# A change to a kernel

A Trainium2 kernel in raw Bass for eight cores. Each change is traced through the code before it is run; then its result is given, and at the end why.

## The inputs

From the reference program:

~~~python
kernel_name = 'mk_sandwich_d1_jaxref_1024_826f98'
def setup_inputs(seed: int = 0):
    np.random.seed(seed)
    _w = jnp.asarray
    def _L0_attn_setup():
        import math
        import jax, jax.numpy as jnp
        import numpy as np
        N_HEAD = 16
        STEP_DIM = 4
        def _make_mask(T):
            m = jnp.tril(jnp.ones((T, T), dtype=jnp.float32))
            cols = jnp.arange(T)
            keep_col = cols % STEP_DIM != STEP_DIM - 1
            return m * keep_col[None, :].astype(jnp.float32)
        key = jax.random.key(seed)
        ks = jax.random.split(key, 9)
        B, T, C = (2, 2048, 1024)
        s = 1.0 / math.sqrt(C)
        return {'x': jax.random.normal(ks[0], (B, T, C), dtype=jnp.float32), 'Wq': jax.random.normal(ks[1], (C, C), dtype=jnp.float32) * s, 'bq': jnp.zeros((C,), dtype=jnp.float32), 'Wk': jax.random.normal(ks[2], (C, C), dtype=jnp.float32) * s, 'bk': jnp.zeros((C,), dtype=jnp.float32), 'Wv': jax.random.normal(ks[3], (C, C), dtype=jnp.float32) * s, 'bv': jnp.zeros((C,), dtype=jnp.float32), 'Wp': jax.random.normal(ks[4], (C, C), dtype=jnp.float32) * s, 'bp': jnp.zeros((C,), dtype=jnp.float32)}
    _L0_attn_in = _L0_attn_setup()
    def _L0_ffn_setup():
        import jax, jax.numpy as jnp
        import numpy as np
        NUM_OPS, B, T, D = (8, 8, 512, 1024)
        key = jax.random.key(seed)
        k1, k2, k3, k4 = jax.random.split(key, 4)
        x = jax.random.normal(k1, (B, T, D), dtype=jnp.float32)
        W = jax.random.normal(k2, (NUM_OPS, D, D), dtype=jnp.float32) * 0.02
        b = jnp.zeros((NUM_OPS, D), dtype=jnp.float32)
        logits = 0.001 * jax.random.normal(k3, (NUM_OPS,), dtype=jnp.float32)
        u = jax.random.uniform(k4, (NUM_OPS,), dtype=jnp.float32, minval=1e-06, maxval=1.0 - 1e-06)
        return {'x': x, 'W': W, 'b': b, 'logits': logits, 'u': u}
    _L0_ffn_in = _L0_ffn_setup()
    _d = {
        "L0_attn_x": _L0_attn_in["x"],
        "L0_attn_Wq": _L0_attn_in["Wq"],
        "L0_attn_bq": _L0_attn_in["bq"],
        "L0_attn_Wk": _L0_attn_in["Wk"],
        "L0_attn_bk": _L0_attn_in["bk"],
        "L0_attn_Wv": _L0_attn_in["Wv"],
        "L0_attn_bv": _L0_attn_in["bv"],
        "L0_attn_Wp": _L0_attn_in["Wp"],
        "L0_attn_bp": _L0_attn_in["bp"],
        "L0_ffn_W": _L0_ffn_in["W"],
        "L0_ffn_b": _L0_ffn_in["b"],
        "L0_ffn_logits": _L0_ffn_in["logits"],
        "L0_ffn_u": _L0_ffn_in["u"],
    }
    _x0 = _d["L0_attn_x"]
    _d["L0_attn_x"] = jax.random.normal(jax.random.fold_in(jax.random.key(seed), 1), (4, 4096, 1024), dtype=_x0.dtype)
    del _x0
    return _d
~~~

## The kernel

This version passes the check below. Parts that the changes do not touch are left out, as marked.

~~~python
import numpy as np
import ml_dtypes
import concourse.bass as bass
import concourse.mybir as mybir
from concourse.bass_utils import run_bass_kernel_spmd
from concourse.bass_core_rust import IndirectOffsetOnAxis
F32 = mybir.dt.float32
BF16 = mybir.dt.bfloat16
I32 = mybir.dt.int32
AF = mybir.ActivationFunctionType
ALU = mybir.AluOpType
AX = mybir.AxisListType
B, T, C, H, D = 4, 4096, 1024, 16, 64
KT = 3072
TQ = 2048
NT = 4
EPS = 1e-5
SBUF_LOW = 2176
SBUF_HIGH = 229368
LOG8 = float(np.log(8.0))
BAND = 86
N0 = [0, 84, 170, 256, 340, 426]
DIAG = [[0], [1], [2, 5], [3, 4]]
def host_masks(r):
    m = np.zeros((128, 6, BAND), dtype=np.float32)
    for j in range(6):
        key = 128 * j + np.arange(128)
        pos = 4 * (key // 3) + key % 3
        query = 2 * (N0[j] + np.arange(BAND)) + r
        m[:, j, :] = pos[:, None] <= query[None, :]
    return np.ascontiguousarray(m.reshape(128, 6 * BAND))
def steps_of(t):
    full = [[(c, 0, 512, 0)] for c in range(6 * t)]
    diag = []
    for js in DIAG:
        off, parts = 0, []
        for j in js:
            parts.append((6 * t + j, N0[j], 512 - N0[j], off))
            off += 512 - N0[j]
        diag.append(parts)
    return full + diag
STEPS = []
FIRST, LAST = [], []
# ... lines 44 to 48 left out
NP = len(STEPS) // 2
BASE = [FIRST[8 * t] for t in range(NT)]
COUNT = [LAST[8 * t + 7] + 1 - FIRST[8 * t] for t in range(NT)]
TAIL = [12, 13, 14, 15]
def masked(s):
    k, parts = STEPS[s]
    return parts[0][0] >= 6 * (k // 8)
def unit_us(u):
    return {"K": 1.32, "Q": 1.73, "V": 1.73, "N": 0.4, "C": 0.2, "O": 1.73, "F": 1.73}[u[0]]
def proj_units(n):
    q = [("Q", n, e) for e in range(8)]
    k0, k1 = [[("K", g, e) for e in range(8)] for g in (2 * n, 2 * n + 1)]
    v0, v1 = [[("V", g, sc, eh) for sc in range(3) for eh in range(2)] for g in (2 * n, 2 * n + 1)]
    k0 = k0[:3] + [("N", "Q", n, 0)] + k0[3:6] + [("N", "Q", n, 1)] + k0[6:]
    v0 = v0[:3] + [("N", "K", 2 * n, 0)] + v0[3:5] + [("N", "K", 2 * n, 1)] + v0[5:]
    v1 = v1[:2] + [("N", "K", 2 * n + 1, 0)] + v1[2:4] + [("N", "K", 2 * n + 1, 1)] + v1[4:] + [("C", n)]
    return q + k0 + v0 + k1 + v1
def lead_units():
    t = [("T", i) for i in range(10)]
    k0, k1 = [[("K", g, e) for e in range(8)] for g in (0, 1)]
    q = [("Q", 0, e) for e in range(8)]
    v = [("V", g, sc, eh) for g in (0, 1) for sc in range(3) for eh in range(2)]
    out = t[:3] + k0[:2] + t[3:4] + k0[2:4] + t[4:5] + k0[4:6] + t[5:6] + k0[6:]
    out += k1[:1] + t[6:7] + k1[1:3] + t[7:8] + k1[3:4] + [("N", "K", 0, 0)] + k1[4:5] + t[8:9] + k1[5:7] + t[9:]
    out += k1[7:] + [("N", "K", 0, 1)] + q[:4] + [("N", "K", 1, 0)] + q[4:] + [("N", "K", 1, 1)]
    out += v[:2] + [("N", "Q", 0, 0)] + v[2:5] + [("N", "Q", 0, 1)] + v[5:8] + [("C", 0)] + v[8:]
    return out
def post_units():
    o = [[("O", s, eh) for eh in range(2)] for s in range(16)]
    f = [[("F", s, eh) for eh in range(2)] for s in range(16)]
    mid = o[0] + o[1]
    for s in range(2, 12):
        mid += o[s] + f[s - 2]
    mid += f[10] + f[11]
    return mid
# ... lines 84 to 96 left out
def whole(u):
    return (u, 0, 8 if u[0] in "KQVOF" else 1)
def step_us(s):
    return sum(w for _, _, w, _ in STEPS[s][1]) / 512
# ... lines 101 to 113 left out
def token_tiles():
    def kv(g):
        return [("kv", 384 * g + 128 * i, g % 2, 128 * i) for i in range(3)]
    def qt(n):
        return [("q", 512 * n + 128 * i, 2, 128 * i) for i in range(4)]
    out = kv(0) + kv(1) + qt(0)
    for n in range(1, 4):
        out += qt(n) + kv(2 * n) + kv(2 * n + 1)
    return out
TILES = token_tiles()
Q_TILE = [6, 10, 20, 30]
KV_TILE = [0, 3, 14, 17, 24, 27, 34, 37]
def make_order():
    ln = {i: 5.0 + 2.7 * i for i in range(10)}
# ... lines 128 to 134 left out
    ln = {i: x - lead_us for i, x in ln.items()}
# ... lines 136 to 168 left out
        elif u[0] in "KQ":
# ... lines 170 to 227 left out
    act.append((-400.0, "warm", 0))
    act.append((ln[9] + 3.0, "gumbel", 0))
    dve.append((ln[9] + 12.0, "select", 0))
    dve.append((ln[39] + 4.4, "ones", 0))
    for m in range(NP):
        for a in range(2):
            x = begin[m] + 0.4 + 1.1 * a
# ... lines 235 to 267 left out
PE_Q, DVE_Q, ACT_Q, POOL_Q, SP_Q = make_order()
def numbers(queue, *kinds):
    out = {}
    for _, kind, key in queue:
        if kind in kinds:
            out[key] = len(out) + 1
    return out
UNITS = [part[0] for _, kind, part in PE_Q if kind == "unit" and part[1] == 0]
UNIT_N = {u: i + 1 for i, u in enumerate(UNITS)}
EVD_N = numbers(DVE_Q, "evict")
EVA_N = numbers(ACT_Q, "evict")
SQ_N = numbers(DVE_Q, "square")
SQUARES = list(SQ_N)
NORM_N = numbers(DVE_Q, "norm")
MASK_N = numbers(POOL_Q, "mask")
ZADD_N = numbers(DVE_Q, "zadd")
FADD_N = numbers(DVE_Q, "fadd")
BROWS = 16
def build_nc():
    nc = bass.Bass("TRN2", target_bir_lowering=False, dynamic_dma_scratch_size=2048)
    xq_d = nc.dram_tensor("xq", [TQ, C], F32, kind="ExternalInput").ap()
    xkv_d = nc.dram_tensor("xkv", [KT, C], F32, kind="ExternalInput").ap()
    wq_d = nc.dram_tensor("wq", [C, C], F32, kind="ExternalInput").ap()
    wk_d = nc.dram_tensor("wk", [C, C], F32, kind="ExternalInput").ap()
    wv_d = nc.dram_tensor("wv", [C, C], F32, kind="ExternalInput").ap()
    wp_d = nc.dram_tensor("wp", [C, C], F32, kind="ExternalInput").ap()
    bq_d = nc.dram_tensor("bq", [128, 8], F32, kind="ExternalInput").ap()
    bk_d = nc.dram_tensor("bk", [128, 8], F32, kind="ExternalInput").ap()
    bv_d = nc.dram_tensor("bv", [1, C], F32, kind="ExternalInput").ap()
    bp_d = nc.dram_tensor("bp", [1, C], F32, kind="ExternalInput").ap()
    wf_d = nc.dram_tensor("wf", [8 * C, C], F32, kind="ExternalInput").ap()
    bf_d = nc.dram_tensor("bf", [8, C], F32, kind="ExternalInput").ap()
    lu_d = nc.dram_tensor("lu", [1, 16], F32, kind="ExternalInput").ap()
    mk_d = nc.dram_tensor("mk", [128, 6 * BAND], F32, kind="ExternalInput").ap()
    out_d = nc.dram_tensor("out", [TQ, C], F32, kind="ExternalOutput").ap()
    zscr_d = nc.dram_tensor("zscr", [32, C], F32, kind="Internal").ap()
# ... lines 304 to 306 left out
    sel_c[64:128, 16:32] = 1.0
    cbf_c = nc.inline_tensor(
        np.concatenate([sel_c, np.full((128, 128), 1.0 / 16.0, dtype=ml_dtypes.bfloat16),
                        np.eye(128, dtype=ml_dtypes.bfloat16)], axis=1), name="c_bf").ap()
    cf = np.zeros((128, 24), dtype=np.float32)
    cf[:, 0:8] = 8 - np.arange(8)[None, :]
    cf[:, 8:16] = 128 * np.arange(8)[None, :] + part[:, None]
# ... lines 314 to 318 left out
    def sb(name, shape, dt):
        size = int(np.prod(shape[1:])) * (2 if dt == BF16 else 4)
        place[name] = top[0]
        top[0] += (size + 31) // 32 * 32
        assert top[0] <= SBUF_HIGH
        return nc.alloc_sbuf_tensor_at(name, shape, dt, offset=place[name])
    def over(name, shape, dt, home, skip=0):
        return nc.alloc_sbuf_tensor_at(name, shape, dt, offset=place[home] + skip)
    Ksb = sb("Ksb", [128, 8, 8, 384], BF16)
    Vsb = sb("Vsb", [128, 24, 1040], BF16)
    QY = sb("QY", [128, NT, 8, 512], BF16)
    wkb = sb("wkb", [128, 8, C], BF16)
    wqb = sb("wqb", [128, 8, C], BF16)
    wvb = sb("wvb", [128, 8, C], BF16)
    Pr = sb("Pr", [128, 4, 2, 512], BF16)
    fmA = sb("fmA", [128, 8, 384], BF16)
    fmB = sb("fmB", [128, 8, 384], BF16)
    yev = [sb(f"yev{i}", [65, C], F32) for i in range(2)]
    zb = sb("zb", [64, C], F32)
    bvb = sb("bvb", [128, C], F32)
    ksq = sb("ksq", [128, 2048], BF16)
    mk = sb("mk_sb", [128, 6, BAND], BF16)
    ln3Tb = sb("ln3Tb", [128, 8, 128], BF16)
    cbf = sb("cbf", [128, 288], BF16)
    cfs = sb("cfs", [128, 24], F32)
    bqc = sb("bqc", [128, 8], F32)
    bkc = sb("bkc", [128, 8], F32)
# ... lines 346 to 354 left out
    prodm = sb("prodm", [128, 8], BF16)
    cc = sb("cc", [128, 8], F32)
    negc = sb("negc", [128, 32], F32)
    zr = sb("zr", [128, 2, 8], F32)
    zi = sb("zi", [128, 2, 8], F32)
    lub = sb("lub", [128, 16], F32)
    gt = sb("gt", [128, 16], F32)
    gsc = sb("gsc", [128, 28], F32)
    gcol = sb("gcol", [128, 8], I32)
    gidx = sb("gidx", [128, 1], I32)
    xs_in = [over(f"xin{i}", [128, C], F32, "Vsb", 18 * 2080 + 4096 * i) for i in range(3)]
    fmQ = over("fmQ", [128, 8, 512], BF16, "Ksb", 6 * 6144)
    xs_lead = xs_in + [over(f"xq{i}", [128, C], F32, "QY", 8192 + 4096 * i) for i in range(6)] + [over("xz", [128, C], F32, "zb")]
    tok = [over(f"tok{i}", [128, C], BF16, "Ksb", 6 * 6144 + 8192 + 2048 * i) for i in range(2)]
# ... lines 369 to 381 left out
    ln3t = [ln3, over("ln3t", [128, C], BF16, "wvb", 8192)]
    fm = [fmA, fmB, fmQ]
    sps = [nc.alloc_psum_tensor(f"sps{i}", [128, 2, 512], F32) for i in range(2)]
    yab = nc.alloc_psum_tensor("yab", [128, 1024], F32)
    pjs = nc.alloc_psum_tensor("pj", [128, 2, 512], F32)
    pj = [pjs[:, i, :] for i in range(2)]
    tail_ps = [pjs[:], sps[0][:], sps[1][:], yab[:].rearrange("p (a f) -> p a f", a=2)]
    def sem(name):
        return nc.alloc_semaphore(name=name)
    s_lead = [sem(f"s_lead{i}") for i in range(10)]
# ... lines 392 to 404 left out
    s_fixed = sem("s_fixed")
# ... lines 406 to 412 left out
    s_apply = sem("s_apply")
    s_unit = sem("s_unit")
    s_evd = sem("s_evd")
# ... lines 416 to 425 left out
    s_mask = sem("s_mask")
    s_pv = sem("s_pv")
    s_ycopy = sem("s_ycopy")
    s_zrow = [sem(f"s_zrow{i}") for i in range(2)]
    s_zinv = sem("s_zinv")
    s_zout = sem("s_zout")
    s_zback = sem("s_zback")
    s_ynorm = sem("s_ynorm")
    s_res = [sem(f"s_res{i}") for i in range(4)]
    s_zadd = sem("s_zadd")
# ... lines 436 to 473 left out
    def evicted(u):
        if u[0] in "KQV":
            return (s_eva, EVA_N[u]) if u in EVA_N else (s_evd, EVD_N[u])
        if u[0] == "N":
            return s_norm, NORM_N[u]
        if u[0] == "C":
            return s_cmax, u[1] + 1
        return (s_zadd, ZADD_N[u[1:]]) if u[0] == "O" else (s_fadd, FADD_N[u[1:]])
    def fm_view(i):
        _, _, slot, col = TILES[i]
        return fm[slot][:, :, col:col + 128]
    def x_of(i):
        return xs_lead[i] if i < 10 else xs_in[i % 3]
    def turn_bank(i):
        return sps[i % 2][:, (i // 2) % 2, :].bitcast(BF16).rearrange("p (c f) -> p c f", c=8)
    def tensor_engine():
        PE = nc.tensor
        def wait_tiles(first, count):
            if first < 10:
                PE.wait_ge(s_feat, first + count)
            else:
                for i in (first + count - 2, first + count - 1):
                    PE.wait_ge(s_fm[i % 2], 16 * (i // 2 - 4))
        def turnin(i):
            PE.wait_ge(s_apply, i + 1)
            if i >= 4:
                PE.wait_ge(s_feat, i - 3)
            for c in range(8):
                mm = PE.transpose(turn_bank(i)[:, c, :], tok[i % 2][:, 128 * c:128 * c + 128], cbf[:, 160:288])
            mm.then_inc(s_turnin, 1)
        def unit(part):
# ... lines 505 to 544 left out
            elif u[0] == "O":
                _, s, eh = u
                t, j = s // 4, s % 4
                if j == 0 and eh == 0 and c0 == 0:
                    PE.wait_ge(s_ynorm, 16 * (t + 1))
                for c in range(c0, c1):
                    if s == 0 and eh == 0 and c % 4 == 0:
                        PE.wait_ge(s_w["wp", c // 4], 16)
# ... lines 553 to 563 left out
            if c1 == whole(u)[2]:
                mm.then_inc(s_unit, 1)
        def qk(m):
            for s in (2 * m, 2 * m + 1):
                k, parts = STEPS[s]
                t, hp = k // 8, k % 8
                if s == 2 * FIRST[8 * t]:
                    qk_ready(t)
                if s >= 2:
                    PE.wait_ge(s_exp, s - 1)
                for c, n0, w, off in parts:
                    g, kc = c // 3, 128 * (c % 3)
                    PE.matmul(sps[s % 2][:, 0, off:off + w], Ksb[0:64, g, hp, kc:kc + 128],
                              QY[0:64, t, hp, n0:n0 + w], start=True, stop=True, tile_position=(0, 0))
                    mm = PE.matmul(sps[s % 2][:, 1, off:off + w], Ksb[64:128, g, hp, kc:kc + 128],
                                   QY[64:128, t, hp, n0:n0 + w], start=True, stop=True, tile_position=(64, 0))
                mm.then_inc(s_qk, 1)
        def qk_ready(t):
            for u in (("K", 2 * t, 7), ("K", 2 * t + 1, 7), ("Q", t, 7)):
                ev_sem, ev_n = evicted(u)
                PE.wait_ge(ev_sem, ev_n)
        def pv(m):
            k, _ = STEPS[2 * m]
            t, hp = k // 8, k % 8
            if m == FIRST[k]:
                if hp == 0:
                    PE.wait_ge(s_evd, EVD_N["V", 2 * t + 1, 2, 1])
                if t == 3 and hp == 0:
                    PE.wait_ge(s_fixed, 4)
                if k > 0:
                    PE.wait_ge(s_ycopy, k)
            for s in (2 * m, 2 * m + 1):
                if masked(s):
                    PE.wait_ge(s_mask, MASK_N[s])
                else:
                    PE.wait_ge(s_exp, s + 1)
                _, parts = STEPS[s]
                for c, n0, w, off in parts:
                    first = s == 2 * FIRST[k]
                    final = s == 2 * LAST[k] + 1 and off + w == 428
                    for hd in range(2):
                        h = 2 * hp + hd
                        mm = PE.matmul(yab[0:65, 512 * hd + n0:512 * hd + n0 + w],
                                       Vsb[:, c, 65 * h:65 * h + 65], Pr[:, s % 4, hd, off:off + w],
                                       start=first, stop=final)
            mm.then_inc(s_pv, 1)
        def tail_begin(s, eh):
            bank = tail_ps[s - 12][:, eh, :]
            PE.matmul(bank, bsel[:], brow[0][:, 512 * eh:512 * eh + 512], start=True, stop=False)
            for c in range(7):
                PE.matmul(bank, QY[:, 3, c, 128 * (s - 12):128 * (s - 11)],
                          wpb[:, c, 512 * eh:512 * eh + 512], start=False, stop=False)
        def tail_end(s, eh):
            PE.matmul(tail_ps[s - 12][:, eh, :], QY[:, 3, 7, 128 * (s - 12):128 * (s - 11)],
                      wpb[:, 7, 512 * eh:512 * eh + 512], start=False, stop=True).then_inc(s_ot, 1)
        def tail_o(s):
            if s == 12:
                PE.wait_ge(s_brow, BROWS)
                PE.wait_ge(s_ynorm, 62)
                for u in UNITS[-2:]:
                    ev_sem, ev_n = evicted(u)
                    PE.wait_ge(ev_sem, ev_n)
            if s == 13:
                PE.wait_ge(s_exp, 2 * NP - 1)
            if s == 14:
                PE.wait_ge(s_exp, 2 * NP)
            if s == 15:
                PE.wait_ge(s_ycopy, 32)
            tail_begin(s, 0)
            if s < 15:
                tail_begin(s, 1)
            else:
                PE.wait_ge(s_ynorm, 64)
                for r in (12, 13, 14):
                    tail_end(r, 0)
                    tail_end(r, 1)
                tail_end(15, 0)
                tail_begin(15, 1)
                tail_end(15, 1)
        def tail_f(s):
            PE.wait_ge(s_turn[s % 2], 16 * (s // 2 + 1))
            for eh in range(2):
                bank = tail_ps[s - 12][:, eh, :]
                PE.matmul(bank, bsel[:], brow[1][:, 512 * eh:512 * eh + 512], start=True, stop=False)
                for c in range(8):
                    mm = PE.matmul(bank, ln3T[s % 2][:, c, :], wfb[:, c, 512 * eh:512 * eh + 512],
                                   start=False, stop=(c == 7))
                mm.then_inc(s_ft, 1)
        PE.wait_ge(s_cbf, 16)
        for _, kind, key in PE_Q:
# ... lines 654 to 658 left out
                qk(key)
            elif kind == "pv":
                pv(key)
            elif kind == "tailo":
                tail_o(key)
            else:
                tail_f(key)
    def vector_engine():
        V = nc.vector
        def stats(i):
            x, st = x_of(i), lnst[:, i % 2, :]
            if i < 10:
                V.wait_ge(s_lead[i], 16)
            else:
                V.wait_ge(s_tok[i % 3], 16 * ((i - 10) // 3 + 1))
            V.bn_stats(out=st[:, 0:6], in_=x[:, 0:512]).then_inc(s_bn, 1)
            V.bn_stats(out=st[:, 6:12], in_=x[:, 512:1024]).then_inc(s_bn, 1)
            V.wait_ge(s_bn, 2 * i + 2)
            V.bn_aggr(out=st[:, 12:14], in_=st[:, 0:12]).then_inc(s_stat, 1)
        def apply(i):
            st = lnst[:, i % 2, :]
            V.wait_ge(s_rstd, i + 1)
            if i >= 12:
                V.wait_ge(s_fm[i % 2], 16 * (i // 2 - 5))
            elif i >= 2:
                V.wait_ge(s_turnin, i - 1)
            V.tensor_scalar(out=tok[i % 2][:], in0=x_of(i)[:], scalar1=st[:, 12:13], scalar2=st[:, 15:16],
                            op0=ALU.subtract, op1=ALU.mult).then_inc(s_apply, 1)
        def evict(u):
            ps = pj[UNIT_N[u] % 2]
            V.wait_ge(s_unit, UNIT_N[u])
            if u[0] == "V":
                _, g, sc, eh = u
                if u == ("V", 0, 0, 0):
                    V.wait_ge(s_bv, 16)
                dst = Vsb[:, 3 * g + sc, :].rearrange("p (h c) -> p h c", c=65)[:, 8 * eh:8 * eh + 8, 0:64]
                V.tensor_tensor(out=dst, in0=ps[:].rearrange("p (h c) -> p h c", c=64),
                                in1=bvb[:, 512 * eh:512 * eh + 512].rearrange("p (h c) -> p h c", c=64),
                                op=ALU.add).then_inc(s_evd, 1)
            elif u[0] == "K":
                _, g, e = u
                V.tensor_scalar(out=Ksb[:, g, e, :], in0=ps[:, 0:384], scalar1=bkc[:, e:e + 1], scalar2=None,
                                op0=ALU.add).then_inc(s_evd, 1)
            else:
                _, t, e = u
                V.tensor_scalar(out=QY[:, t, e, :], in0=ps[:], scalar1=bqc[:, e:e + 1], scalar2=None,
                                op0=ALU.add).then_inc(s_evd, 1)
        def square(u):
            _, what, n, half = u
# ... lines 708 to 711 left out
            if what == "K":
                src = Ksb[:, n, 4 * half:4 * half + 4, :].rearrange("p e f -> p (e f)")
                V.tensor_tensor(out=ksq[:, 0:1536], in0=src, in1=src, op=ALU.mult).then_inc(s_sq, 1)
            else:
                src = QY[:, n, 4 * half:4 * half + 4, :].rearrange("p e f -> p (e f)")
                V.tensor_tensor(out=ksq[:], in0=src, in1=src, op=ALU.mult).then_inc(s_sq, 1)
        def norm(u):
            _, what, n, half = u
            ps = pj[UNIT_N[u] % 2]
            V.wait_ge(s_unit, UNIT_N[u])
            if what == "K":
                V.reduce_max(out=nkm[:, half, n:n + 1], in_=ps[:, 0:384], axis=AX.X).then_inc(s_norm, 1)
            else:
                V.reduce_max(out=nqm[:, half:half + 1], in_=ps[:], axis=AX.X).then_inc(s_norm, 1)
        def bound(n):
            V.wait_ge(s_norm, max(NORM_N["N", "K", 2 * n + 1, 1], NORM_N["N", "Q", n, 1]))
            V.reduce_max(out=dgt[:, 0:2], in_=nkm[:, :, 0:2 * n + 2], axis=AX.X).then_inc(s_bnd, 1)
            V.wait_ge(s_bnd, 4 * n + 1)
            V.tensor_tensor(out=dgt[:, 2:4], in0=dgt[:, 0:2], in1=nqm[:], op=ALU.mult).then_inc(s_bnd, 1)
            V.wait_ge(s_bnd, 4 * n + 2)
            for h in range(2):
                V.tensor_scalar(out=prodm[:, 4 * h:4 * h + 4], in0=cfs[:, 16 + 4 * h:20 + 4 * h],
                                scalar1=dgt[:, 2 + h:3 + h], scalar2=None, op0=ALU.mult).then_inc(s_bnd, 1)
        def cmax(n):
            V.wait_ge(s_unit, UNIT_N["C", n])
            V.tensor_scalar(out=cc[:], in0=pj[UNIT_N["C", n] % 2][:, 0:8], scalar1=1e-12, scalar2=None,
                            op0=ALU.max).then_inc(s_cmax, 1)
        def negate(n):
            V.wait_ge(s_croot, n + 1)
            V.tensor_scalar(out=negc[:, 8 * n:8 * n + 8], in0=cc[:], scalar1=0.5, scalar2=-1.0,
                            op0=ALU.add, op1=ALU.mult).then_inc(s_negc, 1)
        def select():
            V.wait_ge(s_gum, 2)
            V.tensor_tensor(out=gsc[:, 0:8], in0=lub[:, 0:8], in1=gt[:, 8:16], op=ALU.subtract).then_inc(s_sel, 1)
            V.wait_ge(s_sel, 1)
            V.reduce_max(out=gsc[:, 8:9], in_=gsc[:, 0:8], axis=AX.X).then_inc(s_sel, 1)
            V.wait_ge(s_sel, 2)
            V.tensor_scalar(out=gsc[:, 9:17], in0=gsc[:, 0:8], scalar1=gsc[:, 8:9], scalar2=None,
                            op0=ALU.is_ge).then_inc(s_sel, 1)
            V.wait_ge(s_sel, 3)
            V.tensor_tensor(out=gsc[:, 0:8], in0=gsc[:, 9:17], in1=cfs[:, 0:8], op=ALU.mult).then_inc(s_sel, 1)
            V.wait_ge(s_sel, 4)
            V.reduce_max(out=gsc[:, 17:18], in_=gsc[:, 0:8], axis=AX.X).then_inc(s_sel, 1)
            V.wait_ge(s_sel, 5)
            V.tensor_scalar(out=gsc[:, 18:19], in0=gsc[:, 17:18], scalar1=-1024.0, scalar2=8192.0,
                            op0=ALU.mult, op1=ALU.add).then_inc(s_sel, 1)
            V.tensor_scalar(out=gidx[:], in0=gsc[:, 17:18], scalar1=-1.0, scalar2=8.0,
                            op0=ALU.mult, op1=ALU.add).then_inc(s_sel, 1)
            V.wait_ge(s_sel, 6)
            V.tensor_scalar(out=gcol[:], in0=cfs[:, 8:16], scalar1=gsc[:, 18:19], scalar2=None,
                            op0=ALU.add).then_inc(s_sel, 1)
        def ycopy(k):
            V.wait_ge(s_pv, LAST[k] + 1)
            if k >= 2:
                V.wait_ge(s_ynorm, 2 * k - 2)
            V.tensor_copy(out=yev[k % 2][:], in_=yab[0:65, :]).then_inc(s_ycopy, 1)
        def zinv(k):
            V.wait_ge(s_zrow[k % 2], 16 * (k // 2 + 1))
            V.reciprocal(out=zi[:, k % 2, :], in_=zr[:, k % 2, :]).then_inc(s_zinv, 1)
        def ynorm(k):
            t, hp = k // 8, k % 8
            V.wait_ge(s_zback, 16 * (k + 1))
            V.tensor_tensor(out=QY[0:64, t, hp, :], in0=yev[k % 2][0:64, 0:512], in1=zb[:, 0:512],
                            op=ALU.mult).then_inc(s_ynorm, 1)
            V.tensor_tensor(out=QY[64:128, t, hp, :], in0=yev[k % 2][0:64, 512:1024], in1=zb[:, 512:1024],
                            op=ALU.mult).then_inc(s_ynorm, 1)
        def zadd(key):
            s, eh = key
            u = ("O", s, eh)
            if u == ("O", 0, 0):
                V.wait_ge(s_bp, 16)
            V.wait_ge(s_unit, UNIT_N[u])
            if s > 0:
                V.wait_ge(s_x1, 2 * s - 1)
                V.wait_ge(s_zbn, 2 * s - 1 + eh)
            V.tensor_tensor(out=zf[:, 512 * eh:512 * eh + 512], in0=pj[UNIT_N[u] % 2][:],
                            in1=bpb[:, 512 * eh:512 * eh + 512], op=ALU.add).then_inc(s_zadd, 1)
        def zstat(s):
            st = zst[:, s % 2, :]
            for eh in range(2):
                V.wait_ge(s_zadd, ZADD_N[s, eh])
                V.bn_stats(out=st[:, 6 * eh:6 * eh + 6], in_=zf[:, 512 * eh:512 * eh + 512]).then_inc(s_zbn, 1)
            V.wait_ge(s_zbn, 2 * s + 2)
            V.bn_aggr(out=st[:, 12:14], in_=st[:, 0:12]).then_inc(s_zstat, 1)
        def x1(s):
# ... lines 797 to 799 left out
            V.scalar_tensor_tensor(out=xr[s % 4][:], in0=zf[:], scalar=st[:, 15:16], in1=xr[s % 4][:],
                                   op0=ALU.mult, op1=ALU.add).then_inc(s_x1, 1)
            V.tensor_tensor(out=sml[:, s % 4, 0:1], in0=st[:, 12:13], in1=st[:, 15:16], op=ALU.mult).then_inc(s_x1, 1)
            V.wait_ge(s_x1, 2 * s + 1)
# ... lines 804 to 807 left out
        def layer3(s):
            xt = xst[:, s % 2, :]
            V.wait_ge(s_xroot, s + 1)
            if s > 0:
                V.wait_ge(s_turn[(s - 1) % 2], 16 * ((s - 1) // 2 + 1))
            V.tensor_scalar(out=ln3[:], in0=xr[s % 4][:], scalar1=xt[:, 12:13], scalar2=xt[:, 15:16],
                            op0=ALU.subtract, op1=ALU.mult).then_inc(s_ln3, 1)
        def fadd(key):
            s, eh = key
            u = ("F", s, eh)
            if u == ("F", 0, 0):
                V.wait_ge(s_bf, 16)
            V.wait_ge(s_unit, UNIT_N[u])
            if s > 0:
                V.wait_ge(s_fin, 2 * s - 1)
            V.tensor_tensor(out=ff[:, 512 * eh:512 * eh + 512], in0=pj[UNIT_N[u] % 2][:],
                            in1=bfb[:, 512 * eh:512 * eh + 512], op=ALU.add).then_inc(s_fadd, 1)
        def fstat(s):
            st = fst[:, s % 2, :]
            for eh in range(2):
                V.wait_ge(s_fadd, FADD_N[s, eh])
                V.bn_stats(out=st[:, 6 * eh:6 * eh + 6], in_=ff[:, 512 * eh:512 * eh + 512]).then_inc(s_fbn, 1)
            V.wait_ge(s_fbn, 2 * s + 2)
            V.bn_aggr(out=st[:, 12:14], in_=st[:, 0:12]).then_inc(s_fstat, 1)
# ... lines 832 to 841 left out
        def tail_z(s):
            j = s - 12
            for eh in range(2):
                V.wait_ge(s_ot, 2 * j + eh + 1)
                V.bn_stats(out=tst[:, j, 6 * eh:6 * eh + 6], in_=tail_ps[j][:, eh, :]).then_inc(s_tzbn, 1)
            V.wait_ge(s_tzbn, 2 * j + 2)
            V.bn_aggr(out=tst[:, j, 12:14], in_=tst[:, j, 0:12]).then_inc(s_tzst, 1)
        def tail_x(s):
# ... lines 850 to 862 left out
            V.tensor_scalar(out=st[:, 49:50], in0=st[:, 28:29], scalar1=-1.0, scalar2=None,
                            op0=ALU.mult).then_inc(s_txst, 1)
        def tail_fs(s):
            j = s - 12
            for eh in range(2):
                V.wait_ge(s_ft, 2 * j + eh + 1)
                V.bn_stats(out=tst[:, j, 32 + 6 * eh:38 + 6 * eh], in_=tail_ps[j][:, eh, :]).then_inc(s_tfbn, 1)
            V.wait_ge(s_tfbn, 2 * j + 2)
            V.bn_aggr(out=tst[:, j, 44:46], in_=tst[:, j, 32:44]).then_inc(s_tfst, 1)
        def tail_last(s):
            j, x = s - 12, xr[s % 4]
            V.wait_ge(s_tfroot, 3 * j + 1)
            for eh in range(2):
                half = x[:, 512 * eh:512 * eh + 512]
                V.scalar_tensor_tensor(out=half, in0=tail_ps[j][:, eh, :], scalar=tst[:, j, 47:48], in1=half,
                                       op0=ALU.mult, op1=ALU.add).then_inc(s_tfin, 1)
        for _, kind, key in DVE_Q:
            if kind == "fixed":
                V.memset(cst[:, 0:1], EPS).then_inc(s_fixed, 1)
                V.memset(cst[:, 1:2], -LOG8).then_inc(s_fixed, 1)
                V.memset(Vsb[:, 0:18, :].rearrange("p t (h c) -> p (t h) c", c=65)[:, :, 64:65],
                         1.0).then_inc(s_fixed, 1)
            elif kind == "ones":
                V.wait_ge(s_apply, 40)
                V.memset(Vsb[:, 18:24, :].rearrange("p t (h c) -> p (t h) c", c=65)[:, :, 64:65],
                         1.0).then_inc(s_fixed, 1)
            elif kind == "select":
                V.wait_ge(s_const, 48)
                select()
# ... lines 892 to 935 left out
    def scalar_engine():
        A = nc.scalar
        def rstd(i):
            st = lnst[:, i % 2, :]
            A.wait_ge(s_stat, i + 1)
            A.activation(out=st[:, 14:15], in_=st[:, 13:14], func=AF.Ln, bias=cst[:, 0:1],
                         scale=1.0).then_inc(s_logv, 1)
            A.wait_ge(s_logv, i + 1)
            A.activation(out=st[:, 15:16], in_=st[:, 14:15], func=AF.Exp, scale=-0.5).then_inc(s_rstd, 1)
        def feature(i):
            A.wait_ge(s_turnin, i + 1)
            A.activation(out=fm_view(i), in_=turn_bank(i), func=AF.Copy).then_inc(s_feat, 1)
        def zroot(s):
            st = zst[:, s % 2, :]
            A.wait_ge(s_zstat, s + 1)
            A.activation(out=st[:, 14:15], in_=st[:, 13:14], func=AF.Ln, bias=cst[:, 0:1],
                         scale=1.0).then_inc(s_zlog, 1)
            A.wait_ge(s_zlog, s + 1)
            A.activation(out=st[:, 15:16], in_=st[:, 14:15], func=AF.Exp, scale=-0.5).then_inc(s_zroot, 1)
        def x1root(s):
            st = xst[:, s % 2, :]
            A.wait_ge(s_xstat, s + 1)
            A.activation(out=st[:, 14:15], in_=st[:, 13:14], func=AF.Ln, bias=cst[:, 0:1],
                         scale=1.0).then_inc(s_xlog, 1)
            A.wait_ge(s_xlog, s + 1)
            A.activation(out=st[:, 15:16], in_=st[:, 14:15], func=AF.Exp, scale=-0.5).then_inc(s_xroot, 1)
        def froot(s):
            st = fst[:, s % 2, :]
            A.wait_ge(s_fstat, s + 1)
            A.activation(out=st[:, 14:15], in_=st[:, 13:14], func=AF.Ln, bias=cst[:, 0:1],
                         scale=1.0).then_inc(s_flog, 1)
            A.wait_ge(s_flog, s + 1)
            A.activation(out=st[:, 15:16], in_=st[:, 14:15], func=AF.Exp, scale=-0.5).then_inc(s_froot, 1)
# ... lines 969 to 981 left out
        def croot(n):
            A.wait_ge(s_cmax, n + 1)
            A.activation(out=cc[:], in_=cc[:], func=AF.Ln).then_inc(s_clog, 1)
            A.wait_ge(s_clog, n + 1)
            A.activation(out=cc[:], in_=cc[:], func=AF.Exp, scale=0.5, bias=cst[:, 1:2]).then_inc(s_croot, 1)
# ... lines 987 to 996 left out
        def tail_zroot(s):
            st = tst[:, s - 12, :]
            A.wait_ge(s_tzst, s - 11)
            A.activation(out=st[:, 14:15], in_=st[:, 13:14], func=AF.Ln, bias=cst[:, 0:1],
                         scale=1.0).then_inc(s_tzlog, 1)
            A.wait_ge(s_tzlog, s - 11)
            A.activation(out=st[:, 15:16], in_=st[:, 14:15], func=AF.Exp, scale=-0.5).then_inc(s_tzroot, 1)
# ... lines 1004 to 1032 left out
        def tail_out(s):
            j, x = s - 12, xr[s % 4]
            A.wait_ge(s_tfroot, 3 * j + 3)
            for eh in range(2):
                half = x[:, 512 * eh:512 * eh + 512]
                A.wait_ge(s_tfin, 2 * j + eh + 1)
                A.activation(out=half, in_=half, func=AF.Identity, bias=tst[:, j, 52:53],
                             scale=1.0).then_inc(s_tdone, 1)
        for _, kind, key in ACT_Q:
            if kind == "warm":
                A.wait_ge(s_fixed, 2)
                A.activation(out=gt[:, 0:1], in_=cst[:, 0:1], func=AF.Ln).then_inc(s_warm, 1)
            elif kind == "feature":
# ... lines 1046 to 1064 left out
            elif kind == "froot":
                froot(key)
            elif kind == "zrow":
                A.wait_ge(s_ycopy, key + 1)
                A.dma_start(out=zr[:, key % 2, :], in_=yev[key % 2][64:65, :]).then_inc(s_zrow[key % 2], 16)
            elif kind == "zout":
                A.wait_ge(s_zinv, key + 1)
                A.dma_start(out=zscr_d[key].rearrange("(p f) -> p f", p=128),
                            in_=zi[:, key % 2, :]).then_inc(s_zout, 16)
            elif kind == "zback":
                A.wait_ge(s_zout, 16 * (key + 1))
                A.wait_ge(s_ynorm, 2 * key)
                A.dma_start(out=zb[:], in_=zscr_d[key].partition_broadcast(64)).then_inc(s_zback, 16)
            elif kind == "tailzroot":
                tail_zroot(key)
            elif kind == "tailln":
# ... lines 1081 to 1085 left out
    def pool_engine():
        G = nc.gpsimd
        def load(name, dst, src, h):
            G.dma_start(out=dst[:, :, 512 * h:512 * h + 512],
                        in_=src[:, 512 * h:512 * h + 512].rearrange("(c p) f -> p c f", p=128)
                        ).then_inc(s_w[name, h], 16)
        def mask(s):
            k, parts = STEPS[s]
            G.wait_ge(s_exp, s + 1)
            for i, (c, _, _, off) in enumerate(parts):
                j = c - 6 * (k // 8)
                view = Pr[:, s % 4, :, off:off + BAND]
                op = G.tensor_tensor(out=view, in0=view, in1=mk[:, j:j + 1, :].broadcast_to([128, 2, BAND]),
                                     op=ALU.mult)
            op.then_inc(s_mask, 1)
        def load_rows(name, dst, src, h):
            G.dma_start(out=dst[:, 4 * h:4 * h + 4, :],
                        in_=src[512 * h:512 * h + 512, :].rearrange("(c p) f -> p c f", p=128)
                        ).then_inc(s_w[name, h], 16)
# ... lines 1105 to 1124 left out
        def bias_select():
            G.wait_ge(s_brow, 12)
            G.memset(bsel[:], 0.0).then_inc(s_brow, 1)
            for i, p in enumerate((0, 32, 64)):
                G.wait_ge(s_brow, 13 + i)
                G.memset(bsel[p:p + 1, :], 1.0).then_inc(s_brow, 1)
            G.wait_ge(s_brow, BROWS)
        for _, kind, key in POOL_Q:
# ... lines 1133 to 1165 left out
    def sync_engine():
        S = nc.sync
        def token(i):
# ... lines 1169 to 1176 left out
            else:
                if i == 10:
                    S.wait_ge(s_w["wq", 1], 16)
                S.wait_ge(s_apply, i - 2 if i >= 13 else i % 3 + 1)
                S.dma_start(out=x_of(i)[:], in_=src[row:row + 128, :]).then_inc(s_tok[i % 3], 16)
        def feature(i):
            what, row, slot, _ = TILES[i]
            S.wait_ge(s_apply, i + 1)
            if what == "q" and row >= 512:
                S.wait_ge(s_unit, UNIT_N["Q", row // 512 - 1, 7])
            if what == "kv" and row >= 768:
                S.wait_ge(s_unit, UNIT_N["V", row // 384 - 2, 2, 1])
            S.dma_start(out=fm_view(i), in_=tok[i % 2][:], transpose=True).then_inc(s_fm[i % 2], 16)
        for _, kind, key in SP_Q:
            if kind == "token":
                token(key)
            elif kind == "consts" and key == 0:
                S.dma_start(out=cbf[:], in_=cbf_c).then_inc(s_cbf, 16)
            elif kind == "consts":
                S.dma_start(out=lub[:], in_=lu_d[0].partition_broadcast(128)).then_inc(s_lu, 16)
                S.dma_start(out=cfs[:], in_=cf_c).then_inc(s_const, 16)
                S.dma_start(out=bqc[:], in_=bq_d).then_inc(s_const, 16)
                S.dma_start(out=bkc[:], in_=bk_d).then_inc(s_const, 16)
                S.dma_start(out=bvb[:], in_=bv_d[0].partition_broadcast(128)).then_inc(s_bv, 16)
            elif kind == "feature":
                feature(key)
            elif kind == "zrow":
                S.wait_ge(s_ycopy, key + 1)
                S.dma_start(out=zr[:, key % 2, :], in_=yev[key % 2][64:65, :]).then_inc(s_zrow[key % 2], 16)
            elif kind == "zout":
                S.wait_ge(s_zinv, key + 1)
                S.dma_start(out=zscr_d[key].rearrange("(p f) -> p f", p=128),
                            in_=zi[:, key % 2, :]).then_inc(s_zout, 16)
            elif kind == "zback":
                S.wait_ge(s_zout, 16 * (key + 1))
                if key > 0:
                    S.wait_ge(s_ynorm, 2 * key)
                S.dma_start(out=zb[:], in_=zscr_d[key].partition_broadcast(64)).then_inc(s_zback, 16)
            elif kind == "biases":
                S.wait_ge(s_unit, UNIT_N["V", 7, 2, 1])
                S.dma_start(out=bpb[:], in_=bp_d[0].partition_broadcast(128)).then_inc(s_bp, 16)
            elif kind == "resid":
                if key == 0:
# ... lines 1220 to 1223 left out
            elif kind == "turn":
# ... lines 1225 to 1232 left out
                staged = ln3 if key < 12 else ln3t[key % 2]
                S.dma_start(out=ln3T[key % 2][:], in_=staged[:], transpose=True).then_inc(s_turn[key % 2], 16)
            elif kind == "tailstore":
                for eh in range(2):
# ... lines 1237 to 1250 left out
_NC_CACHE = {}
def _get_nc():
    if "nc" not in _NC_CACHE:
        _NC_CACHE["nc"] = build_nc()
    return _NC_CACHE["nc"]
# ... lines 1256 to 1296 left out
~~~

## The check

Each version is built for the chip and then run in the instruction-level simulator with its race detector on. The run must end, and the outputs must be finite and agree with the reference within bounds. A version can fail by a data race, a semaphore race, a deadlock, NaN or inf, wrong values, a read of memory that it has not written, or a refusal by the build. The simulator fills memory that was never written with NaN and refuses most reads of bytes that still belong to an earlier tile.

## Change 1, to the kernel above

~~~diff
--- before.py
+++ after.py
@@ -228,7 +228,6 @@
     act.append((-400.0, "warm", 0))
     act.append((ln[9] + 3.0, "gumbel", 0))
     dve.append((ln[9] + 12.0, "select", 0))
-    dve.append((ln[39] + 4.4, "ones", 0))
     for m in range(NP):
         for a in range(2):
             x = begin[m] + 0.4 + 1.1 * a
@@ -307,7 +306,8 @@
     sel_c[64:128, 16:32] = 1.0
     cbf_c = nc.inline_tensor(
         np.concatenate([sel_c, np.full((128, 128), 1.0 / 16.0, dtype=ml_dtypes.bfloat16),
-                        np.eye(128, dtype=ml_dtypes.bfloat16)], axis=1), name="c_bf").ap()
+                        np.eye(128, dtype=ml_dtypes.bfloat16), np.ones((128, 32), dtype=ml_dtypes.bfloat16),
+                        np.zeros((128, 32), dtype=ml_dtypes.bfloat16)], axis=1), name="c_bf").ap()
     cf = np.zeros((128, 24), dtype=np.float32)
     cf[:, 0:8] = 8 - np.arange(8)[None, :]
     cf[:, 8:16] = 128 * np.arange(8)[None, :] + part[:, None]
@@ -325,7 +325,7 @@
     def over(name, shape, dt, home, skip=0):
         return nc.alloc_sbuf_tensor_at(name, shape, dt, offset=place[home] + skip)
     Ksb = sb("Ksb", [128, 8, 8, 384], BF16)
-    Vsb = sb("Vsb", [128, 24, 1040], BF16)
+    Vsb = sb("Vsb", [128, 24, C], BF16)
     QY = sb("QY", [128, NT, 8, 512], BF16)
     wkb = sb("wkb", [128, 8, C], BF16)
     wqb = sb("wqb", [128, 8, C], BF16)
@@ -333,13 +333,14 @@
     Pr = sb("Pr", [128, 4, 2, 512], BF16)
     fmA = sb("fmA", [128, 8, 384], BF16)
     fmB = sb("fmB", [128, 8, 384], BF16)
-    yev = [sb(f"yev{i}", [65, C], F32) for i in range(2)]
-    zb = sb("zb", [64, C], F32)
+    yev = sb("yev", [128, 2, 512], F32)
+    zev = sb("zev", [128, 2, 512], F32)
+    zb = sb("zb", [128, 2, 512], F32)
     bvb = sb("bvb", [128, C], F32)
     ksq = sb("ksq", [128, 2048], BF16)
     mk = sb("mk_sb", [128, 6, BAND], BF16)
     ln3Tb = sb("ln3Tb", [128, 8, 128], BF16)
-    cbf = sb("cbf", [128, 288], BF16)
+    cbf = sb("cbf", [128, 352], BF16)
     cfs = sb("cfs", [128, 24], F32)
     bqc = sb("bqc", [128, 8], F32)
     bkc = sb("bkc", [128, 8], F32)
@@ -355,14 +356,14 @@
     prodm = sb("prodm", [128, 8], BF16)
     cc = sb("cc", [128, 8], F32)
     negc = sb("negc", [128, 32], F32)
-    zr = sb("zr", [128, 2, 8], F32)
-    zi = sb("zi", [128, 2, 8], F32)
+    zr = sb("zr", [64, 2, 2, 16], F32)
+    zi = sb("zi", [64, 2, 2, 16], F32)
     lub = sb("lub", [128, 16], F32)
     gt = sb("gt", [128, 16], F32)
     gsc = sb("gsc", [128, 28], F32)
     gcol = sb("gcol", [128, 8], I32)
     gidx = sb("gidx", [128, 1], I32)
-    xs_in = [over(f"xin{i}", [128, C], F32, "Vsb", 18 * 2080 + 4096 * i) for i in range(3)]
+    xs_in = [over(f"xin{i}", [128, C], F32, "Vsb", 18 * 2048 + 4096 * i) for i in range(3)]
     fmQ = over("fmQ", [128, 8, 512], BF16, "Ksb", 6 * 6144)
     xs_lead = xs_in + [over(f"xq{i}", [128, C], F32, "QY", 8192 + 4096 * i) for i in range(6)] + [over("xz", [128, C], F32, "zb")]
     tok = [over(f"tok{i}", [128, C], BF16, "Ksb", 6 * 6144 + 8192 + 2048 * i) for i in range(2)]
@@ -382,10 +383,11 @@
     ln3t = [ln3, over("ln3t", [128, C], BF16, "wvb", 8192)]
     fm = [fmA, fmB, fmQ]
     sps = [nc.alloc_psum_tensor(f"sps{i}", [128, 2, 512], F32) for i in range(2)]
-    yab = nc.alloc_psum_tensor("yab", [128, 1024], F32)
+    yzs = nc.alloc_psum_tensor("yz", [128, 2, 512], F32)
+    yps, zps = yzs[:, 0, :], yzs[:, 1, :]
     pjs = nc.alloc_psum_tensor("pj", [128, 2, 512], F32)
     pj = [pjs[:, i, :] for i in range(2)]
-    tail_ps = [pjs[:], sps[0][:], sps[1][:], yab[:].rearrange("p (a f) -> p a f", a=2)]
+    tail_ps = [pjs[:], sps[0][:], sps[1][:], yzs[:]]
     def sem(name):
         return nc.alloc_semaphore(name=name)
     s_lead = [sem(f"s_lead{i}") for i in range(10)]
@@ -426,10 +428,12 @@
     s_mask = sem("s_mask")
     s_pv = sem("s_pv")
     s_ycopy = sem("s_ycopy")
+    s_zcopy = sem("s_zcopy")
+    s_zsum = sem("s_zsum")
     s_zrow = [sem(f"s_zrow{i}") for i in range(2)]
     s_zinv = sem("s_zinv")
     s_zout = sem("s_zout")
-    s_zback = sem("s_zback")
+    s_zback = [sem(f"s_zback{i}") for i in range(2)]
     s_ynorm = sem("s_ynorm")
     s_res = [sem(f"s_res{i}") for i in range(4)]
     s_zadd = sem("s_zadd")
@@ -546,7 +550,7 @@
                 _, s, eh = u
                 t, j = s // 4, s % 4
                 if j == 0 and eh == 0 and c0 == 0:
-                    PE.wait_ge(s_ynorm, 16 * (t + 1))
+                    PE.wait_ge(s_ynorm, 8 * (t + 1))
                 for c in range(c0, c1):
                     if s == 0 and eh == 0 and c % 4 == 0:
                         PE.wait_ge(s_w["wp", c // 4], 16)
@@ -588,8 +592,6 @@
             if m == FIRST[k]:
                 if hp == 0:
                     PE.wait_ge(s_evd, EVD_N["V", 2 * t + 1, 2, 1])
-                if t == 3 and hp == 0:
-                    PE.wait_ge(s_fixed, 4)
                 if k > 0:
                     PE.wait_ge(s_ycopy, k)
             for s in (2 * m, 2 * m + 1):
@@ -603,9 +605,26 @@
                     final = s == 2 * LAST[k] + 1 and off + w == 428
                     for hd in range(2):
                         h = 2 * hp + hd
-                        mm = PE.matmul(yab[0:65, 512 * hd + n0:512 * hd + n0 + w],
-                                       Vsb[:, c, 65 * h:65 * h + 65], Pr[:, s % 4, hd, off:off + w],
-                                       start=first, stop=final)
+                        for half in range(2):
+                            j = 64 * hd + 32 * half
+                            PE.matmul(yps[j:j + 32, n0:n0 + w], Vsb[:, c, 64 * h + 32 * half:64 * h + 32 * half + 32],
+                                      Pr[:, s % 4, hd, off:off + w], start=first, stop=final, tile_position=(0, j))
+        def rowsum(m):
+            k, _ = STEPS[2 * m]
+            first, final = m == FIRST[k], m == LAST[k]
+            if first and k > 0:
+                PE.wait_ge(s_zcopy, k)
+            if first and k < 8:
+                for hd in range(2):
+                    PE.matmul(zps[64 + 32 * hd:96 + 32 * hd, :], cbf[:, 320:352], Pr[:, 2 * m % 4, hd, :],
+                              start=True, stop=False, tile_position=(0, 64 + 32 * hd))
+            for i in range(len(STEPS[2 * m][1])):
+                for a in range(2):
+                    _, n0, w, off = STEPS[2 * m + a][1][i]
+                    for hd in range(2):
+                        j = 32 * (2 * a + hd)
+                        mm = PE.matmul(zps[j:j + 32, n0:n0 + w], cbf[:, 288:320], Pr[:, (2 * m + a) % 4, hd, off:off + w],
+                                       start=first and not (a == 1 and k < 8), stop=final and off > 0, tile_position=(0, j))
             mm.then_inc(s_pv, 1)
         def tail_begin(s, eh):
             bank = tail_ps[s - 12][:, eh, :]
@@ -619,7 +638,7 @@
         def tail_o(s):
             if s == 12:
                 PE.wait_ge(s_brow, BROWS)
-                PE.wait_ge(s_ynorm, 62)
+                PE.wait_ge(s_ynorm, 31)
                 for u in UNITS[-2:]:
                     ev_sem, ev_n = evicted(u)
                     PE.wait_ge(ev_sem, ev_n)
@@ -629,11 +648,12 @@
                 PE.wait_ge(s_exp, 2 * NP)
             if s == 15:
                 PE.wait_ge(s_ycopy, 32)
+                PE.wait_ge(s_zcopy, 32)
             tail_begin(s, 0)
             if s < 15:
                 tail_begin(s, 1)
             else:
-                PE.wait_ge(s_ynorm, 64)
+                PE.wait_ge(s_ynorm, 32)
                 for r in (12, 13, 14):
                     tail_end(r, 0)
                     tail_end(r, 1)
@@ -659,6 +679,7 @@
                 qk(key)
             elif kind == "pv":
                 pv(key)
+                rowsum(key)
             elif kind == "tailo":
                 tail_o(key)
             else:
@@ -691,10 +712,8 @@
                 _, g, sc, eh = u
                 if u == ("V", 0, 0, 0):
                     V.wait_ge(s_bv, 16)
-                dst = Vsb[:, 3 * g + sc, :].rearrange("p (h c) -> p h c", c=65)[:, 8 * eh:8 * eh + 8, 0:64]
-                V.tensor_tensor(out=dst, in0=ps[:].rearrange("p (h c) -> p h c", c=64),
-                                in1=bvb[:, 512 * eh:512 * eh + 512].rearrange("p (h c) -> p h c", c=64),
-                                op=ALU.add).then_inc(s_evd, 1)
+                V.tensor_tensor(out=Vsb[:, 3 * g + sc, 512 * eh:512 * eh + 512], in0=ps[:],
+                                in1=bvb[:, 512 * eh:512 * eh + 512], op=ALU.add).then_inc(s_evd, 1)
             elif u[0] == "K":
                 _, g, e = u
                 V.tensor_scalar(out=Ksb[:, g, e, :], in0=ps[:, 0:384], scalar1=bkc[:, e:e + 1], scalar2=None,
@@ -763,17 +782,19 @@
         def ycopy(k):
             V.wait_ge(s_pv, LAST[k] + 1)
             if k >= 2:
-                V.wait_ge(s_ynorm, 2 * k - 2)
-            V.tensor_copy(out=yev[k % 2][:], in_=yab[0:65, :]).then_inc(s_ycopy, 1)
+                V.wait_ge(s_ynorm, k - 1)
+            V.tensor_copy(out=yev[:, k % 2, :], in_=yps[:]).then_inc(s_ycopy, 1)
+            V.tensor_copy(out=zev[:, k % 2, :], in_=zps[:]).then_inc(s_zcopy, 1)
         def zinv(k):
-            V.wait_ge(s_zrow[k % 2], 16 * (k // 2 + 1))
-            V.reciprocal(out=zi[:, k % 2, :], in_=zr[:, k % 2, :]).then_inc(s_zinv, 1)
+            V.wait_ge(s_zrow[k % 2], 32 * (k // 2 + 1))
+            V.tensor_tensor(out=zi[:, k % 2, 0, :], in0=zr[:, k % 2, 0, :], in1=zr[:, k % 2, 1, :],
+                            op=ALU.add).then_inc(s_zsum, 1)
+            V.wait_ge(s_zsum, k + 1)
+            V.reciprocal(out=zi[:, k % 2, 1, :], in_=zi[:, k % 2, 0, :]).then_inc(s_zinv, 1)
         def ynorm(k):
             t, hp = k // 8, k % 8
-            V.wait_ge(s_zback, 16 * (k + 1))
-            V.tensor_tensor(out=QY[0:64, t, hp, :], in0=yev[k % 2][0:64, 0:512], in1=zb[:, 0:512],
-                            op=ALU.mult).then_inc(s_ynorm, 1)
-            V.tensor_tensor(out=QY[64:128, t, hp, :], in0=yev[k % 2][0:64, 512:1024], in1=zb[:, 512:1024],
+            V.wait_ge(s_zback[k % 2], 32 * (k // 2 + 1))
+            V.tensor_tensor(out=QY[:, t, hp, :], in0=yev[:, k % 2, :], in1=zb[:, k % 2, :],
                             op=ALU.mult).then_inc(s_ynorm, 1)
         def zadd(key):
             s, eh = key
@@ -880,12 +901,6 @@
             if kind == "fixed":
                 V.memset(cst[:, 0:1], EPS).then_inc(s_fixed, 1)
                 V.memset(cst[:, 1:2], -LOG8).then_inc(s_fixed, 1)
-                V.memset(Vsb[:, 0:18, :].rearrange("p t (h c) -> p (t h) c", c=65)[:, :, 64:65],
-                         1.0).then_inc(s_fixed, 1)
-            elif kind == "ones":
-                V.wait_ge(s_apply, 40)
-                V.memset(Vsb[:, 18:24, :].rearrange("p t (h c) -> p (t h) c", c=65)[:, :, 64:65],
-                         1.0).then_inc(s_fixed, 1)
             elif kind == "select":
                 V.wait_ge(s_const, 48)
                 select()
@@ -1065,16 +1080,21 @@
             elif kind == "froot":
                 froot(key)
             elif kind == "zrow":
-                A.wait_ge(s_ycopy, key + 1)
-                A.dma_start(out=zr[:, key % 2, :], in_=yev[key % 2][64:65, :]).then_inc(s_zrow[key % 2], 16)
+                A.wait_ge(s_zcopy, key + 1)
+                for a in range(2):
+                    A.dma_start(out=zr[:, key % 2, a, :], in_=zev[64 * a:64 * a + 64:32, key % 2, :]
+                                ).then_inc(s_zrow[key % 2], 16)
             elif kind == "zout":
                 A.wait_ge(s_zinv, key + 1)
-                A.dma_start(out=zscr_d[key].rearrange("(p f) -> p f", p=128),
-                            in_=zi[:, key % 2, :]).then_inc(s_zout, 16)
+                A.dma_start(out=zscr_d[key].rearrange("(p f) -> p f", p=64),
+                            in_=zi[:, key % 2, 1, :]).then_inc(s_zout, 16)
             elif kind == "zback":
                 A.wait_ge(s_zout, 16 * (key + 1))
-                A.wait_ge(s_ynorm, 2 * key)
-                A.dma_start(out=zb[:], in_=zscr_d[key].partition_broadcast(64)).then_inc(s_zback, 16)
+                A.wait_ge(s_ynorm, key - 1)
+                for hd in range(2):
+                    A.dma_start(out=zb[64 * hd:64 * hd + 64, key % 2, :],
+                                in_=zscr_d[key, 512 * hd:512 * hd + 512].partition_broadcast(64)
+                                ).then_inc(s_zback[key % 2], 16)
             elif kind == "tailzroot":
                 tail_zroot(key)
             elif kind == "tailln":
@@ -1201,17 +1221,22 @@
             elif kind == "feature":
                 feature(key)
             elif kind == "zrow":
-                S.wait_ge(s_ycopy, key + 1)
-                S.dma_start(out=zr[:, key % 2, :], in_=yev[key % 2][64:65, :]).then_inc(s_zrow[key % 2], 16)
+                S.wait_ge(s_zcopy, key + 1)
+                for a in range(2):
+                    S.dma_start(out=zr[:, key % 2, a, :], in_=zev[64 * a:64 * a + 64:32, key % 2, :]
+                                ).then_inc(s_zrow[key % 2], 16)
             elif kind == "zout":
                 S.wait_ge(s_zinv, key + 1)
-                S.dma_start(out=zscr_d[key].rearrange("(p f) -> p f", p=128),
-                            in_=zi[:, key % 2, :]).then_inc(s_zout, 16)
+                S.dma_start(out=zscr_d[key].rearrange("(p f) -> p f", p=64),
+                            in_=zi[:, key % 2, 1, :]).then_inc(s_zout, 16)
             elif kind == "zback":
                 S.wait_ge(s_zout, 16 * (key + 1))
-                if key > 0:
-                    S.wait_ge(s_ynorm, 2 * key)
-                S.dma_start(out=zb[:], in_=zscr_d[key].partition_broadcast(64)).then_inc(s_zback, 16)
+                if key > 1:
+                    S.wait_ge(s_ynorm, key - 1)
+                for hd in range(2):
+                    S.dma_start(out=zb[64 * hd:64 * hd + 64, key % 2, :],
+                                in_=zscr_d[key, 512 * hd:512 * hd + 512].partition_broadcast(64)
+                                ).then_inc(s_zback[key % 2], 16)
             elif kind == "biases":
                 S.wait_ge(s_unit, UNIT_N["V", 7, 2, 1])
                 S.dma_start(out=bpb[:], in_=bp_d[0].partition_broadcast(128)).then_inc(s_bp, 16)
~~~

### Trace

1. Diff, in order.
 - The DVE "ones" entry and both `Vsb` ones memsets go, with `V.wait_ge(s_apply, 40)`.
 - `cbf` grows to 352 columns (32 ones, 32 zeros).
 - `Vsb` rows become 1024 wide, and the `xin` overlays start at 18*2048.
 - `yev`, `zev`, `zb` become [128,2,512]; `zr`, `zi` become [64,2,2,16].
 - PSUM `yab` becomes `yzs` (`yps`, `zps`).
 - New semaphores are `s_zcopy`, `s_zsum` and `s_zback[2]`; `s_ynorm` counts one per head pair.
 - `pv` is split into 32-column tiles, and new `rowsum` carries the `s_pv` increment.
 - `ycopy`, `zinv`, `ynorm`, `zrow`, `zout` and `zback` follow on DVE, ACT and SP.

2. Space. `Vsb` loses 24*16*2 = 768 bytes. `cbf` gains 128. `zr` and `zi` each go from 64 to 256 bytes, +384 together. `yev` was 8192, now `yev` plus `zev` is 8192; `zb` keeps 4096. Net is -256. The overlays end at 36864 + 12288 = 49152 = 24*2048, exactly the end of `Vsb`. PSUM is 4 + 2 + 2 = 8 banks. All fits. The overlay lines 369 to 381 are unseen.

3. Constants. Widths are 32 + 128 + 128 + 32 + 32 = 352. Ones sit at 288:320, zeros at 320:352, identity still at 160:288. PE waits `s_cbf` 16 before its loop.

4. PV tiles. For hd, half: j = 0, 32, 64, 96, weights `Vsb[:, c, 64h+32half : +32]`, output `yps[j:j+32]`, K = 128, row tile 0. The Trainium skill's TensorE page allows output starts 0/32/64/96 as column tiles. Does `start=first` in one tile clear another's bits? The PSUM page says clearing is per bank and quadrant, and each j is its own quadrant. The first step has one part of width 512 (t = 0: chunk 0, n0 = 0), so every column is initialised. The last part is j = 4: off 256 + w 172 = 428, so stop matches.

5. Rowsum. j = 32*(2a+hd), so a = 0 uses rows 0..63 and a = 1 rows 64..127. Head 0, m = FIRST: step 0 is 512 wide; step 1 has n0 = 84, w = 428. Are columns 0..83 of rows 64..127 left unwritten? For k < 8 the zero-weight matmul starts both upper quadrants over all 512 columns, and a = 1 then has start False. Its moving operand is `Pr[:, 2m%4]`, whose step is 512 wide and already waited for by `pv`. For k = 8 and up the first pair is full width, so a = 1 starts normally. The last pair is [2,5] with [3,4], two parts each; the loop over the even step's length covers both. stop falls at off 342 and off 256. The first pair has one part each. Closed for heads 0, 8 and 31.

6. `s_pv` now fires on the last rowsum matmul. Matmuls complete in program order, so it covers the PV reads of `Pr` and `Vsb` as well. One increment per m remains, so `LAST[k] + 1` is unchanged.

7. Bank turnover. `pv(k)` waits `s_ycopy` k; `rowsum` waits `s_zcopy` k before touching `zps`. While DVE copies `zps`, PE may write only `yps`, another bank. The zero matmul comes after the wait. The tail waits `s_ycopy` 32 and `s_zcopy` 32 before `yzs`. No collision.

8. Denominator path. zrow a copies `zev` rows 64a and 64a+32, [2,512], into [64,16]: 1024 elements, hd 0 to partitions 0..31, hd 1 to 32..63. The partition stride is in dim 0, where a DMA takes its partitions. `zi` slot 0 gets the sum, `s_zsum` k+1 orders the reciprocal into slot 1. zout writes 64 x 16 in order, and zback spreads elements 512hd.. over partitions 64hd... `yps` rows are 64hd + d, so `ynorm` multiplies matching rows and writes the same `QY` layout as before.

9. Semaphore counts. Two DMAs per head pair give 32 on `s_zrow[k%2]` and `s_zback[k%2]`; waits are 32*(k//2+1). Can head k+2 fill head k's count? zrow(k+2) waits `s_zcopy` k+3, whose `ycopy(k+2)` waits `s_ynorm` k+1, hence `ynorm(k)`, hence zinv(k). zback(k+2) waits `s_ynorm` k+1 directly. Neither can. Key 0 and 1 need no `zb` wait: `xz` there was tile 9, whose features feed Q 0 before any attention. Key 31 waits 30, so `ynorm(29)` freed the slot.

10. Could zout(k+1) meet zback(k)'s wait on the single `s_zout`? That depends on the SP and ACT queue orders in omitted lines of `make_order`; the relaxed `s_ynorm` wait comes after the `s_zout` wait in zback, so it does not move zout earlier than that point in the queue. The next zback may issue earlier, but zout(k+1) still needs zinv(k+1).

11. Slot reuse: `yev`, `zev`, `zr` and `zi` of head k are rewritten only after `ynorm(k)` through `ycopy(k+2)`. `ynorm(k)` reads `yev` after zback; the y copy precedes the z copy on DVE, a strict FIFO, and the old `Vsb` ones memset was likewise covered by a later `s_evd`.

12. `s_ynorm` totals 32: O waits 8(t+1), tail waits 31 and 32, `ycopy` k-1. No printed old count remains. `s_fixed` ends at 2; the only printed waits are the removed 4 and "warm" at 2.

13. Removed `s_apply` 40. V chunks 18 to 23 share bytes with `xin`. V 6 of chunks 18 and 19 overwrites `xin0`, last used by tile 39, and V 6's unit waits only up to tile 36. Can the evict overtake `apply(39)`? Both are on DVE; apply(39) waits `s_rstd` 40, so its load is over, and feature(37) is released by V 5, while Q 3 and K 6 units (16 of them) precede V 6. SP's feature(39) waits `s_apply` 40 and later zback DMAs carry that to DVE. Exact queue places are in omitted `make_order`, so the printed lines do not show a failure.

14. V evict now writes 512 contiguous bf16 from PSUM and SBUF `bvb`, legal on DVE. V reads are 64h..64h+64, all written by the 2 evicts per chunk.

15. Weighing. No certain fault appears. The riskiest access is V 6's evict over `xin0` after the dropped wait, likely closed by DVE order behind `apply(39)` together with zback chains; next is the upper half of `zps` at t = 0, closed by the zero matmul. Hidden `s_ynorm` or `yev0` uses are a lesser doubt. The forecast is a pass.

Verdict before the run: it passes the check (chance of passing: 79 in 100).

### Result

The version passed the check. It also gave the right result on a Trainium2 chip.

## Why change 1 passed

A near version deadlocked:

~~~text
DeadlockException: Deadlock detected!
simulate(): machine quiescent with 5 timeline(s) still parked — deadlock:
  Core 0: ACT waits for PE, PE waits for ACT.
  Core 0: ACT is stuck at I-7836 (EventSemaphore, just before kernel.py:1010): s_pv (Sem162) is 0 and must be >= 1. PE I-6008 (Matmult, kernel.py:626) would add 1, but comes 5337 instructions after I-671, where PE is stuck; 3 more instructions would add to it.
  Core 0: PE is stuck at I-671 (EventSemaphore, just before kernel.py:531): s_eva (Sem151) is 28 and must be >= 29. ACT I-7842 (Activation, kernel.py:995) would add 1, but comes 6 instructions after I-7836, where ACT is stuck; 43 more instructions would add to it.
[cut]
~~~

From that version to this one:

~~~diff
--- before.py
+++ after.py
@@ -680,9 +680,9 @@
             elif kind == "pv":
                 pv(key)
+                rowsum(key)
             elif kind == "tailo":
                 tail_o(key)
             else:
                 tail_f(key)
-                rowsum(key)
     def vector_engine():
         V = nc.vector
~~~

The place most easily broken is the handoff of `s_pv`. The change takes `mm.then_inc(s_pv, 1)` off the end of `pv` and leaves it only at the end of `rowsum`, so each `pv` needs its own `rowsum`. The dispatch line `rowsum(key)` directly after `pv(key)` supplies that: one increment per pair m, in PE program order, after both the value and the row-sum matmuls. `ycopy`, with `V.wait_ge(s_pv, LAST[k] + 1)`, counts on it.

The near version put that line after `tail_f(key)` instead. No `pv` then raised `s_pv`. The message shows `s_pv` at 0 with ACT needing 1, and the first increment at PE I-6008, 5337 instructions beyond PE's stop at I-671. "3 more instructions would add to it" makes four, one for each entry of `TAIL`. PE waited on ACT for `s_eva` 29, and ACT waited on PE. ACT's wait is likely for reuse of a `Pr` slot; its line is left out.

The deciding rule, that a wait must not need an increment queued behind an instruction that is itself stalled on the waiting engine, comes from the code and the message. Completion order of matmuls comes from the Trainium skill's TensorE page.

The trace in hindsight. The forecast was right. Step 6 decided it: one `s_pv` increment per m, after both sets of matmuls; it did not quote the dispatch line.

Step 11 is unsupported in "the old `Vsb` ones memset was likewise covered by a later `s_evd`": there were two, and the one on chunks 18 to 23 had its own wait, `PE.wait_ge(s_fixed, 4)`.

Step 10 rests on omitted queue orders. Step 13 says so of itself, yet step 15 counts "DVE order behind `apply(39)`" in what closes the access, a guess. The passing run settles both doubts for this schedule. The recounted bytes (-256), PSUM banks (8), `cbf` width (352), 32-per-head-pair semaphore waits and final offsets (342 and 256) hold.

To carry over. When a change moves a semaphore increment from one helper into another, check that the new helper is dispatched once for every old increment and ahead of any wait that needs it.
